# A change to a kernel

A Trainium2 kernel in raw Bass. Each change is traced through the code before it is run; then its result is given, and at the end why.

## The kernel

This version passes the check below. Parts that the changes do not touch are left out, as marked.

~~~python
from contextlib import ExitStack
import concourse.bass as bass
from concourse import mybir
P = 128
F = 128
HEADS, HD = 4, 32
J = 8
GE = J * P
U = 4
V = 8
C = 4
PN = 128
# ... lines 13 to 15 left out
XU = 4
B = 32
# ... lines 18 to 21 left out
H = P // 2
# ... lines 23 to 25 left out
ACT = mybir.ActivationFunctionType
AX = mybir.AxisListType
# ... lines 28 to 33 stand in the diff
    PAD = N + P
    PAD_SRC = -(-N // P) * P
    FULL, REST = E // GE, E % GE
    CH = [(k, min(P, G - k)) for k in range(0, G, P)]
    PADDED = [k for k, (g0, n) in enumerate(CH) if g0 + n > FULL]
    T = -(-N // NT)
    PN_LAST = (N - (T - 1) * NT) // C
    WINDOWS = -(-N // P)
    GU, GV = G // U, G // V
    GC = G + U
# ... lines 44 to 49 left out
    with ExitStack() as ctx:
        def sb(name, shape, dt=F32):
            return ctx.enter_context(nc.sbuf_tensor(name, shape, dt))
        def sem(name):
            return ctx.enter_context(nc.semaphore(name))
        def sems(name, n):
            return [sem(f"{name}{i}") for i in range(n)]
        def dram(name, shape, dt=F32):
            return nc.dram_tensor(name, shape, dt, kind="Internal").ap()
        table0 = dram("table0", [N + P, TW])
        score_dst = dram("score_dst", [N + P, 3 * HEADS], BF16)
        x1 = dram("x1", [N + P, F])
        late = dram("late", [N + P, F])
# ... lines 63 to 68 stand in the diff
        iota_b = sb("iota_b", [P, 2, B, J], BF16)
        iota_m = sb("iota_m", [P, 4, B])
        place = sb("place", [P, KH])
        dump = sb("dump", [P, J])
        dump_k = sb("dump_k", [P, J])
        ident = sb("ident", [P, P])
        ident_b = sb("ident_b", [P, P], BF16)
# ... lines 76 to 92 left out
        srcf = sb("srcf", [P, GC, J])
        dstf = sb("dstf", [P, GC, J])
        src_i = sb("src_i", [P, G + V, J], I32)
        key = sb("key", [P, GC, 2, J], BF16)
        pos = sb("pos", [P, GC, J])
        ends = sb("ends", [P, 4])
        base = sb("base", [P, G + 1])
        span = sb("span", [P, G + 1])
# ... lines 101 to 103 left out
        win = sb("win", [P, G + 1])
# ... lines 105 to 119 left out
        hot_t = sb("hot_t", [P, 2, J, P], BF16)
# ... lines 121 to 133 left out
        sidx = sb("sidx", [P, V, J], I32)
        sdw = sb("sdw", [P, U, 3 * HEADS], BF16)
        nodes_w = sb("nodes_w", [P, U, 2 * F])
        ea = sb("ea", [P, U, J * F])
# ... lines 138 to 144 stand in the diff
        lin = sb("lin", [P, J, HEADS])
        to_edge = sb("to_edge", [P, 2, GE])
        to_node = sb("to_node", [P, 2, GE])
        msg = sb("msg", [P, 2, GE])
# ... lines 149 to 159 stand in the diff
        hot_j = hot[:].rearrange("p t (j r b) -> p t j r b", j=J, r=4)
        to_edge_b = to_edge[:, 0, :].bitcast(BF16)[:, 0:GE]
        ab = rows[:].rearrange("p s j f -> p s (j f)")[:, :, 0:2 * C * 2 * F].rearrange(
            "p s (h c f) -> p s h c f", h=2, c=C)
        flat_gat = gat[:].rearrange("p s f -> p (s f)")
# ... lines 165 to 168 left out
        def fetched(v):
            return gat[:, v, :] if v < U else rows[:, v - U].rearrange("p j f -> p (j f)")[:, 0:J * TW]
        sums = [xn[:, k % XU, k // XU, :] for k in range(V)]
        table_of = [(h if h < 2 * V - 1 else 1) % 3 for h in range(2 * V)]
        iota_w = hot[:].rearrange("p t n -> p (t n)").bitcast(F32)[:, 0:U * 2 * H].rearrange("p (s a n) -> p s a n", s=U, a=2)
# ... lines 174 to 179 stand in the diff
        same = to_edge[:, 1, 0:2 * P].rearrange("p (h n) -> p h n", h=2)
        iota_u = msg[:, 1, 0:B * J]
# ... lines 182 to 184 left out
        consts, weights, w_ps, w_sb = sem("consts"), sem("weights"), sem("w_ps"), sem("w_sb")
        edges_in = sem("edges_in")
        prep_dve, prep_diag, prep_ps = sem("prep_dve"), sem("prep_diag"), sem("prep_ps")
        real_up, turned, idx_up = sem("real_up"), sem("turned"), sem("idx_up")
        hist_hot, hist_ps, hist_up, total_ps = sem("hist_hot"), sem("hist_ps"), sem("hist_up"), sem("total_ps")
        first_up, first_ps = sem("first_up"), sem("first_ps")
        counted_up, counted_ps = sem("counted_up"), sem("counted_ps")
        windows_known = sem("windows_known")
        tails = sem("tails")
        x_in = sems("x_in", XU)
        x_copied, t_stored = sem("x_copied"), sems("t_stored", XU)
        node_dve, node_var, node_std, node_xn = sem("node_dve"), sem("node_var"), sem("node_std"), sem("node_xn")
        node_rstd, node_scales, node_xd = sem("node_rstd"), sem("node_scales"), sem("node_xd")
        node_tp, node_ht, node_ps, half_up = sem("node_tp"), sem("node_ht"), sem("node_ps"), sem("half_up")
        node_out, scores_dve, scores_up = sem("node_out"), sem("scores_dve"), sem("scores_up")
        a_first, a_second, b_first, b_second = sem("a_first"), sem("a_second"), sem("b_first"), sem("b_second")
        nodes_done = sem("nodes_done")
# ... lines 202 to 209 stand in the diff
        acc_up, copied0 = sem("acc_up"), sem("copied0")
        x1_in, x1_st = sem("x1_in"), sem("x1_st")
        hot_up, turned_ps, turned_sb = sem("hot_up"), sem("turned_ps"), sem("turned_sb")
        counts_ps = sem("counts_ps")
        run_dve, digits_up = sem("run_dve"), sem("digits_up")
        equal_ps, earlier_up, places_ps, picked_up, pos_up = (
            sem("equal_ps"), sem("earlier_up"), sem("places_ps"), sem("picked_up"), sem("pos_up"))
        ea_in, bw_in = sems("ea_in", U), sems("bw_in", U)
        ea_tp, ea_t, z1_up, part_up = sem("ea_tp"), sem("ea_t"), sem("z1_up"), sem("part_up")
        dve1, sidx_up = sem("dve1"), sem("sidx_up")
        placed = sems("placed", U)
        all_placed = sem("all_placed")
        rows_in, aw_in = sems("rows_in", U), sems("aw_in", U)
        iota_up, to_node2, to_edge_ps, to_edge2 = sem("iota_up"), sem("to_node2"), sem("to_edge_ps"), sem("to_edge2")
# ... lines 224 to 231 stand in the diff
            return PN_LAST if isinstance(t, int) and t == T - 1 else PN
        def node_rows(table, t):
            return table[bass.ds(t * NT, used(t) * C), :].rearrange("(p c) f -> p (c f)", c=C)
        LAST, LC = 10, N * F // P // 10
        flat_rows = rows[:].rearrange("p s j f -> p (s j f)")
        flat_ea = ea[:].rearrange("p s f -> p (s f)")
        def last_rows(table, k):
            return table[k * (N // LAST):(k + 1) * (N // LAST), :].rearrange("r f -> (r f)").rearrange("(p e) -> p e", p=P)
        def sums_a(k):
            return flat_rows[:, k % 6 * LC:(k % 6 + 1) * LC]
        def sums_b(k):
            return (flat_ea if k % 2 else flat_gat)[:, k % 6 // 2 * LC:(k % 6 // 2 + 1) * LC]
        def sums_c(k):
            at = (to_node, to_edge, msg, xt, t0, hot)[k % 6]
            at = at[:].rearrange({3: "p a b -> p (a b)", 4: "p a b c -> p (a b c)"}[len(at.shape)])
# ... lines 247 to 252 stand in the diff
            sp.wait_ge(consts, N_PADS)
            for k, (g0, n) in enumerate(CH):
                full = max(0, min(n, FULL - g0))
                for s, arr in enumerate((src, dst)):
                    even = full // 16 * 16
                    sp.dma_start(prep_int(k)[0:even, s, :], arr[g0 * GE:(g0 + even) * GE].rearrange(
                        "(g e) -> g e", e=GE)).then_inc(edges_in, 16)
                    if even < full:
                        sp.dma_start(prep_int(k)[even:full, s, :], arr[(g0 + even) * GE:(g0 + full) * GE].rearrange(
                            "(g e) -> g e", e=GE)).then_inc(edges_in, 16)
                    else:
                        sp.sem_inc(edges_in, 16)
                    if REST and g0 <= FULL < g0 + n:
                        sp.dma_start(prep_int(k)[full:full + 1, s, 0:REST],
                                     arr[FULL * GE:E].rearrange("(g e) -> g e", g=1)).then_inc(edges_in, 16)
# ... lines 268 to 275 left out
            def load_nodes(layer, t, i, s):
                sp.wait_ge(node_xd, layer * T + t + 1)
                sp.wait_ge(node_xn, layer * T + t + 1)
                sp.dma_start(xt[0:used(t), s].rearrange("p c f -> p (c f)"),
                             node_rows(x1 if layer else x, t)).then_inc(x_in[s], 16)
            def nodes(layer):
                with sp.Fori(0, T // XU) as i:
# ... lines 283 to 285 left out
                if layer == 0:
                    for k in range(LAST):
                        sp.dma_start(last_rows(x1, k), last_rows(x, k)).then_inc(x_copied, 16)
                sp.wait_ge(nodes_done, layer + 1)
# ... lines 290 to 295 stand in the diff
                sp.sem_inc(past_waits, 1)
                with sp.Fori(0, GU) as i:
                    for table in (late, later):
# ... lines 299 to 306 stand in the diff
            sp.wait_ge(pass_done[0], 2 * passes + 1)
            sp.sem_inc(past_waits, 1)
            def load_edges(g, s, n):
                whole, part = n // J, n % J
                if n == GE:
                    whole, part = P // 2, J
                last = whole + (P // 2 if n == GE else 1)
# ... lines 314 to 319 left out
                if part:
                    sp.dma_start(ea[whole:last, s, 0:part * F], rows_of[whole * J:n, :].rearrange(
                        "(p j) f -> p (j f)", j=part)).then_inc(ea_in[s], 16)
# ... lines 323 to 328 stand in the diff
                sp.wait_ge(z1_up, 4 * (U * turn + s + 1))
                sp.sem_inc(past_waits, 1)
                first = window_start(g)
# ... lines 332 to 337 stand in the diff
                sp.sem_inc(past_waits, 1)
                for s in range(U):
                    load_window(w * GU, s, s)
                with sp.Fori(0, GU - 2) as i:
                    for s in range(U):
                        load_part(w * GU + i + 1, U * i + U + s, s, GE)
                for s in range(U):
                    g = G - U + s
                    load_part(w * GU + GU - 1, g, s, GE if g < FULL else REST if g == FULL else 0)
# ... lines 347 to 357 stand in the diff
                sp.dma_start(rows[:, s].rearrange("p (a j) f -> p a (j f)", a=2), parts[bass.ds(g * GE, GE), :].rearrange(
                    "(a p j) f -> p a (j f)", a=2, j=J // 2)).then_inc(rows_in[s], 16)
            with sp.Fori(0, passes2) as w:
                sp.wait_ge(pass_go[2], w + 1)
                sp.sem_inc(past_waits, 1)
                with sp.Fori(0, GU) as i:
                    for s in range(U):
                        sp.wait_ge(pre_up, 2 * (U * (w * GU + i) + s + 1))
                        load_rows(U * i + s, s)
                        for side in range(2):
                            first = sp.value_load(win_src_i[0:1, bass.ds(2 * (U * i + s) + side, 1)], min_val=0, max_val=N)
                            sp.dma_start(nodes_w[side * H:(side + 1) * H, s, :], table_a[bass.ds(first, H), :]).then_inc(
                                aw_in[s], 16)
                sp.sem_inc(pass_done[2], 1)
# ... lines 372 to 378 stand in the diff
                    sp.dma_start(last_rows(out, k - 5), sums_a(k - 5)).then_inc(out_st[(k - 5) % 6], 16)
            for k in range(LAST - 5, LAST):
# ... lines 381 to 387 stand in the diff
            def const(ins):
                step[0] += 1
# ... lines 390 to 432 left out
            for s in range(XU):
                at = N + P // XU * s
# ... lines 435 to 442 left out
            for k in range(4):
                at = E + k * per
# ... lines 445 to 448 left out
            def store_outs(layer, t, s):
# ... lines 450 to 456 left out
                else:
                    pool.wait_ge(b_second, 2 * t + 4)
                    pool.sem_inc(past_waits, 1)
# ... lines 460 to 462 left out
                    pool.sem_inc(past_waits, 1)
                    pool.dma_start(node_rows(table_a, t),
                                   ab[0:used(t), s, 0].rearrange("p c f -> p (c f)")).then_inc(t_stored[s], 16)
            def nodes(layer):
# ... lines 467 to 471 left out
                for s in range(XU):
                    pool.wait_ge(t_stored[s], 32 * (slot_rounds(s, layer + 1) + 1))
            nodes(0)
# ... lines 475 to 480 stand in the diff
            with pool.Fori(0, passes) as w:
                with pool.Fori(0, GV) as i:
                    for s in range(V):
                        pool.wait_ge(slot_up, w * G + V * i + s + 1)
                        pool.sem_inc(past_waits, 1)
# ... lines 486 to 492 left out
            with pool.Fori(0, passes) as w:
                with pool.Fori(0, GU) as i:
                    turn = pool.snap(w * GU + i)
                    for s in range(U):
                        q = U * turn + s
                        pool.wait_ge(sidx_up, q + 1)
# ... lines 499 to 536 left out
        def _(pe):
# ... lines 538 to 543 left out
            for c in range(4):
                mmi = pe.matmul(ps[:, 4 + c // 2, (c % 2) * P:(c % 2) * P + P], ones[:], diag[:, c, :],
# ... lines 546 to 549 left out
            for k, (g0, n) in enumerate(CH):
                for s in range(2):
                    pe.wait_ge(real_up, 2 * k + s + 1)
                    for j in range(J):
                        mmi = pe.transpose(ps[:, 4 * k + 2 * s + j // 4, (j % 4) * P:(j % 4) * P + n],
# ... lines 555 to 557 left out
            def node_turned(layer, t, s):
# ... lines 559 to 563 left out
                for c in range(C):
                    mmi = pe.transpose(tp[:, c * PN:(c + 1) * PN], xn[0:PN, s, c, :], ident[0:PN, 0:PN])
                mmi.then_inc(node_tp, 1)
            def node_products(layer, t, s):
# ... lines 568 to 572 left out
                for c in range(C):
# ... lines 574 to 576 left out
                    mmi = pe.matmul(ps[0:PN, c, 0:width], ht[:, s % 2, c * PN:(c + 1) * PN], wt[:, 0:width],
                                    start=True, stop=True)
                    if layer == 1 and c % 2 == 1:
                        mmi.then_inc(half_up, 1)
                if layer == 0:
                    mmi.then_inc(node_ps, 1)
            def nodes(layer):
                node_turned(layer, 0, 0)
                with pe.Fori(0, T // XU) as i:
                    for s in range(XU):
# ... lines 587 to 598 stand in the diff
            pe.matmul(ps[:, 0, :], zero_b[:, 0:P], zero_b[:, 0:2 * 2 * F], start=True, stop=False)
            with pe.Fori(0, GU) as i:
                for s in range(U):
                    pe.wait_ge(hist_hot, U * i + s + 1)
                    for h in range(2):
                        mmi = pe.matmul(ps[:, 0, 2 * F * h:2 * F * (h + 1)],
# ... lines 605 to 607 left out
                    mmi.then_inc(hist_ps, 1)
            pe.matmul(ps[:, 0, :], zero_b[:, 0:P], zero_b[:, 0:2 * 2 * F], start=False, stop=True).then_inc(hist_ps, 1)
            pe.wait_ge(hist_up, 1)
            for h in range(2):
                mmi = pe.matmul(ps[:, 1, 0:B], same[:, h, :], hist[:, h, :], start=(h == 0), stop=(h == 1))
            mmi.then_inc(total_ps, 1)
# ... lines 614 to 619 left out
            passes = pe.value_load(passes_i[0:1, 0, 2:3], min_val=1, max_val=WINDOWS)
            def find_places(s, q):
                pe.wait_ge(earlier_up, 2 * q + 2)
                for j in range(J):
                    at = ps[:, 4, F + j * B:F + (j + 1) * B]
                    pe.matmul(at, hot_t[:, s % 2, j, :], digits[:, s % 2, j, :], start=True, stop=False)
                    mmi = pe.matmul(at, earlier[:, j, :], ones_b[:], start=False, stop=True)
                mmi.then_inc(places_ps, 1)
            def turn_keys(s, q):
                pe.wait_ge(hot_up, q + 1)
                for j in range(J):
                    twice = hot_j[:, s, j].rearrange("p r b -> p (r b)")
                    pe.transpose(turned_b[:, j, :], twice, ident_b[:]).then_inc(turned_ps, 1)
                    mmi = pe.matmul(ps[:, 7, j * B:J * B], twice,
# ... lines 634 to 636 left out
            def sum_messages(s, q):
# ... lines 638 to 641 left out
                for j in range(J):
                    mmi = pe.matmul(out_ps, to_node[:, s % 2, j * P:(j + 1) * P],
                                    msg[:, s % 2, j * F:(j + 1) * F], start=(j == 0), stop=(j == J - 1))
                mmi.then_inc(acc_up, 1)
            def match_keys(s, q):
                pe.wait_ge(turned_sb, 2 * q + 2)
                for h in range(2):
                    pe.matmul(ps[:, 3 + 3 * h, :], ident_b[:], before_b[:].rearrange("p t n -> p (t n)"),
                              start=True, stop=False, skip_group_check=True)
                    for j in range(4 * h, 4 * h + 4):
                        mmi = pe.matmul(ps[:, 3 + 3 * h, (j % 4) * P:(j % 4 + 1) * P], hot_t[:, s % 2, j, :],
                                        hot_t[:, s % 2, j, :], start=False, stop=(j % 4 == 3), skip_group_check=True)
                    mmi.then_inc(equal_ps, 1)
            def by_dst_step(s, q, turn, w, first):
                if s > 0 or not first:
                    pe.wait_ge(digits_up, q)
                    turn_keys((s - 1) % U, q - 1)
                    sum_messages((s - 1) % U, q - 1)
# ... lines 660 to 676 stand in the diff
                    turn = pe.snap(w * GU + i + 1)
                    for s in range(U):
# ... lines 679 to 693 left out
            def turn_edges(s, q, turn):
                pe.wait_ge(ea_in[s], 32 * (turn + 1))
                for h in range(2):
                    pe.wait_ge(ea_t, 2 * q + h + 1)
                    for j in range(4 * h, 4 * h + 4):
# ... lines 699 to 707 stand in the diff
                    pe.wait_ge(part_up, 4 * q + k + 1)
                    for j in range(2 * k, 2 * k + 2):
                        z = ps[:, 4 + k, (j % 2) * 2 * F:(j % 2 + 1) * 2 * F]
                        pe.matmul(z, eat[:, s % 2, j // 4, (j % 4) * P:(j % 4 + 1) * P], w_edge[:],
                                  start=True, stop=False)
                        mmi = pe.matmul(z, to_edge[:, s % 2, j * P:(j + 1) * P], nodes_w[:, s, :],
# ... lines 714 to 733 stand in the diff
                for u in range(J // 2):
                    mmi = pe.transpose(ps[:, s % 2, u * P:(u + 1) * P], by_src[:, s, u].rearrange("p a n -> p (a n)"),
                                       ident[:])
                mmi.then_inc(to_edge_ps, 1)
            def add_sources(s, q, turn):
                pe.wait_ge(to_edge2, q + 1)
                pe.wait_ge(aw_in[s], 32 * (turn + 1))
                for u in range(J // 2):
                    if u % 2 == 0:
                        pe.wait_ge(pre_up, 2 * (U - 1) + 2 * q + u // 2 + 1)
                    for a in range(2):
                        mmi = pe.matmul(ps[:, 4 + u // 2 * 2 + a, (u % 2) * 2 * F:(u % 2 + 1) * 2 * F],
                                        to_edge[a * H:(a + 1) * H, s % 2, u * P:(u + 1) * P],
                                        nodes_w[a * H:(a + 1) * H, s, :], start=True, stop=True)
                        if u % 2 == 1:
                            mmi.then_inc(z2_up, 1)
            def sum_rows(s, q):
                pe.wait_ge(copied2, 2 * q + 2)
                pe.wait_ge(m_up, q + 3)
                for u in range(J // 2):
                    for a in range(2):
                        at = (u // 2 * 4 + 2 * a + u % 2) * F
                        mmi = pe.matmul(ps[a * H:(a + 1) * H, 2 + a, 0:F], by_src[:, s, u, a, :],
# ... lines 757 to 775 left out
        def _(act):
# ... lines 777 to 786 left out
            act.sem_inc(a_second, 2)
# ... lines 788 to 793 stand in the diff
                                     bias=eps[0:PN, :]).then_inc(node_std, 1)
# ... lines 795 to 803 left out
            def outs(layer, t, i, s):
                act.wait_ge(t_stored[s], 32 * (i + slot_rounds(s, layer) + 1))
# ... lines 806 to 840 left out
            passes = act.value_load(passes_i[0:1, 0, 2:3], min_val=1, max_val=WINDOWS)
# ... lines 842 to 919 left out
            with act.Fori(0, passes2) as w:
                act.wait_ge(pass_go[2], w + 1)
                act.sem_inc(past_waits, 1)
# ... lines 923 to 934 left out
            act.sem_inc(past_waits, 1)
            for k in range(LAST):
                if k >= 6:
                    act.wait_ge(both_added, k - 5)
                act.dma_start(sums_b(k), last_rows(late, k)).then_inc(both_in[k % 6], 16)
                act.dma_start(sums_c(k), last_rows(later, k)).then_inc(both_in[k % 6], 16)
# ... lines 941 to 946 stand in the diff
            dve.sem_inc(z1_up, 4 * U)
# ... lines 948 to 951 left out
            dve.sem_inc(sums_added, V - 2)
# ... lines 953 to 956 left out
            def link(ins):
                step[0] += 1
                ins.then_inc(prep_dve, 1)
                dve.wait_ge(prep_dve, step[0])
            dve.wait_ge(edges_in, 96 * len(CH))
            link(nc.vector.memset(ends[:], 0.0))
            for k, (g0, n) in enumerate(CH):
                for s in range(2):
# ... lines 965 to 970 stand in the diff
                link(nc.vector.tensor_reduce(ends[0:n, 2 + k:3 + k], prep_tmp[0:n], AX.X, ALU.max))
            link(nc.vector.tensor_tensor(ends[:, 2:4], ends[:, 2:4], ends[:, 0:2], ALU.subtract))
            dve.wait_ge(consts, N_CONST)
            for c in range(4):
                link(nc.vector.tensor_scalar(diag[:, c, :], ident[:], ends[:, c:c + 1], None, ALU.mult))
# ... lines 976 to 1048 left out
            def nodes(layer):
# ... lines 1050 to 1071 left out
                    split_scores(T - 1, (T - 1) % XU)
                if layer == 1:
# ... lines 1074 to 1094 stand in the diff
                                               rel[:, s % U, :].unsqueeze(2).to_broadcast([P, J, P]), ALU.is_equal)
            def dst_of(g):
                return dstf[:, bass.ds(g, 1), :].rearrange("p g j -> p (g j)")
            def next_gather(s, g):
                nc.vector.tensor_copy(sidx[:, s, :], src_i[:, bass.ds(g, 1), :].rearrange(
# ... lines 1100 to 1137 left out
            at, d = 1, 1
            while d < B:
                link(nc.vector.tensor_copy(total[:, 3 - at, 0:d], total[:, at, 0:d]))
                link(nc.vector.tensor_tensor(total[:, 3 - at, d:B], total[:, at, d:B], total[:, at, 0:B - d], ALU.add))
                at, d = 3 - at, 2 * d
# ... lines 1143 to 1169 left out
            passes = dve.value_load(passes_i[0:1, 0, 2:3], min_val=1, max_val=WINDOWS)
# ... lines 1171 to 1191 left out
            def messages(s, q, turn):
# ... lines 1193 to 1195 left out
                nc.vector.tensor_reduce(lin[:], ps[:, 4, SCORES:SCORES + J * 3 * HEADS].rearrange(
                    "p (j k h) -> p j h k", j=J, k=3), AX.X, ALU.add).then_inc(dve0, 1)
                dve.wait_ge(dve0, 3 * q + 1)
                nc.vector.tensor_tensor(lin[:], lin[:], row[:, :, F:TW], ALU.add).then_inc(dve0, 1)
                dve.wait_ge(dve0, 3 * q + 2)
                nc.vector.scalar_tensor_tensor(att, lin[:], SLOPE, lin[:], ALU.mult, ALU.max).then_inc(dve0, 1)
                dve.wait_ge(dve0, 3 * q + 3)
                nc.vector.tensor_tensor(
                    msg[:, s % 2, :].rearrange("p (j h d) -> p j h d", j=J, h=HEADS),
                    row[:, :, 0:F].rearrange("p j (h d) -> p j h d", h=HEADS),
                    att.unsqueeze(3).to_broadcast([P, J, HEADS, HD]), ALU.mult).then_inc(msgs0, 1)
            def add_sums(q):
                dve.wait_ge(acc_up, q + 1)
                dve.wait_ge(x1_in, 16 * (q + 1))
                nc.vector.tensor_tensor(x1o[:], ps[:, 4, 0:F], x1w[:], ALU.add).then_inc(copied0, 1)
            def by_dst_step(v, q, g, turn, w, first):
                f = q + w
                s = v % U
                last = v > 0 or not first
                if last:
# ... lines 1216 to 1223 stand in the diff
                    split_run((s - 1) % U, q - 1, w)
                one_hot(s, g).then_inc(hot_up, 1)
                dve.wait_ge(rel_up[0], f + 1)
                dve.wait_ge(copied0, q + 1)
                by_edge(s, iota_ps).then_inc(to_node0, 1)
                if last:
                    dve.wait_ge(expanded, U + q + 1)
                if v > 1 or not first:
                    dve.wait_ge(places_ps, q - 1)
# ... lines 1233 to 1235 left out
            with dve.Fori(0, passes) as w:
# ... lines 1237 to 1246 left out
                messages(V - 1, q - 1, w * GV + GV - 1)
                dve.wait_ge(msgs0, q)
                next_gather(V - 1, G - 1 + V)
                dve.wait_ge(counts_ps, q)
                split_run(U - 1, q - 1, w)
                dve.wait_ge(places_ps, q - 1)
                pick(U - 2, q - 2, G - 2)
# ... lines 1254 to 1294 stand in the diff
                dve.wait_ge(sum_up, q + 1)
                nc.vector.tensor_tensor(
                    by_src[:, s], iota_w[:, s].unsqueeze(1).to_broadcast([P, J // 2, 2, H]),
                    rows[:, s, :, 2 * F:2 * F + 1].rearrange("p (a u) o -> p u a o", a=2).to_broadcast([P, J // 2, 2, H]),
                    ALU.is_equal).then_inc(to_node2, 1)
            def add_rows(s, q, h):
                dve.wait_ge(z2_up, 4 * q + 2 * h + 10)
                nc.vector.tensor_tensor(
                    pre[:, s % 2, 4 * h:4 * h + 4, :].rearrange("p (a j) f -> p a j f", a=2),
                    ps[:, 4 + 2 * h:6 + 2 * h, :].rearrange("p a (j f) -> p a j f", j=2),
                    rows[:, s].rearrange("p (a h j) f -> p a h j f", a=2, h=2)[:, :, h, :, 0:2 * F], ALU.add).then_inc(pre_up, 1)
            def gated(s, q):
                dve.wait_ge(acts, 2 * q + 2)
                dve.wait_ge(sum_up, q + 3)
                nc.vector.scalar_tensor_tensor(
                    msg[:, s % 2, :].rearrange("p (j f) -> p j f", j=J), pre[:, s % 2, :, 0:F], 0.0, sig[:, s % 2],
                    ALU.max, ALU.mult).then_inc(m_up, 1)
# ... lines 1312 to 1319 left out
            with dve.Fori(0, passes2) as w:
# ... lines 1321 to 1330 left out
                    add_rows(U - 1, q - 1, h)
                gated(U - 2, q - 2)
# ... lines 1333 to 1340 stand in the diff
def kernel(**inputs):
    import numpy as _np
# ... lines 1343 to 1356 left out
~~~

## The check

Each version is built for the chip and then run in the instruction-level simulator with its race detector on. The run must end, and the outputs must be finite and agree with the reference within bounds. A version can fail by a data race, a semaphore race, a deadlock, NaN or inf, wrong values, a read of memory that it has not written, or a refusal by the build. The simulator fills memory that was never written with NaN and refuses most reads of bytes that still belong to an earlier tile.

## Change 1, to the kernel above

~~~diff
--- before.py
+++ after.py
@@ -28,6 +28,7 @@
 F32 = mybir.dt.float32
 BF16 = mybir.dt.bfloat16
 I32 = mybir.dt.int32
+I16 = mybir.dt.int16
 def gnn_kernel(nc, x, src, dst, edge_attr, W, a, W_weight, b_weight, W_gate, b_gate, out):
     N, E = x.shape[0], src.shape[0]
     G = -(-E // (GE * U)) * U
@@ -63,6 +64,7 @@
         later = dram("later", [N + P, F])
         table_a = dram("table_a", [N + P, 2 * F])
         table_b = dram("table_b", [N + P, 2 * F])
+        dst_rows = dram("dst_rows", [2 * P, GE], I16)
         parts = dram("parts", [(G + 1) * GE, YW])
         iota_n = sb("iota_n", [P, P])
         iota_p = sb("iota_p", [P, 1])
@@ -138,7 +140,6 @@
         gat = sb("gat", [P, U, J * TW])
         rows = sb("rows", [P, U, J, YW])
         rel = sb("rel", [P, U, J])
-        rel_b = sb("rel_b", [P, J], BF16)
         above = sb("above", [P, J])
         inside = sb("inside", [P, J])
         shift = sb("shift", [P, J])
@@ -149,11 +150,11 @@
         x1w = sb("x1w", [P, F])
         x1o = sb("x1o", [P, F])
         ps = ctx.enter_context(nc.psum_tensor("ps", [P, 8, 512], F32))
-        spread = ps[:, 0:2, :]
         iota_ps = ps[:, 5, 0:P]
         iota_m_ps = ps[:, 5, P + J * HEADS:P + J * HEADS + 2 * B]
         att = ps[:, 5, P:P + J * HEADS].rearrange("p (j h) -> p j h", j=J)
         tp = ps[:, 6, :]
+        numbers = span
         SCORES = F + J * B
         turned_b = ps[:, 2, :].bitcast(BF16).rearrange("p (j e) -> p j e", j=J)
         hot_r = hot[:].rearrange("p t (r b j) -> p t r b j", r=4, b=B)
@@ -174,6 +175,13 @@
         def prep_int(k):
             return rows[:, k].rearrange("p j f -> p (j f)")[:, 0:2 * GE].bitcast(I32).rearrange(
                 "p (s e) -> p s e", s=2)
+        def short_ids(k):
+            return gat[:, k, 0:GE // 2].bitcast(I16)
+        def ids0(s):
+            return to_edge[:, 1, s * GE // 2:(s + 1) * GE // 2].bitcast(I16)
+        def ids1(s):
+            at = hot_t[:].rearrange("p t j e -> p (t j e)") if s < 2 else key[:].rearrange("p g d j -> p (g d j)")
+            return at[:, s % 2 * GE:(s % 2 + 1) * GE].bitcast(I16)
         def prep_real(k, s):
             return ea[:, 2 * k + s, :]
         diag = to_edge[:, 0, 0:4 * P].rearrange("p (c n) -> p c n", c=4)
@@ -202,8 +210,9 @@
         past_waits = sem("past_waits")
         pass_dve = sems("pass_dve", 3)
         pass_go, pass_done = sems("pass_go", 3), sems("pass_done", 3)
-        rel_up, rel_b_up = sems("rel_up", 2), sems("rel_b_up", 2)
-        spread_up, to_edge_up = sems("spread_up", 2), sems("to_edge_up", 2)
+        rel_up, to_edge_up = sems("rel_up", 2), sems("to_edge_up", 2)
+        short_up, ids_stored = sem("short_up"), sem("ids_stored")
+        ids0_in, ids1_in = sems("ids0_in", 2), sems("ids1_in", U)
         slot_up, msgs0, expanded = sem("slot_up"), sem("msgs0"), sem("expanded")
         gathered, sdw_in = sems("gathered", V), sems("sdw_in", U)
         dve0, to_node0 = sem("dve0"), sem("to_node0")
@@ -224,8 +233,7 @@
         z2_up, pre_up, acts, m_up = sem("z2_up"), sem("pre_up"), sem("acts"), sem("m_up")
         sum_up, copied2 = sem("sum_up"), sem("copied2")
         zeroed, added, sums_added = sem("zeroed"), sems("added", 3), sem("sums_added")
-        both_in, out_st, both_added = sems("both_in", 6), sems("out_st", 6), sem("both_added")
-        late_added = sem("late_added")
+        both_in, out_st, both_added = sems("both_in", 6), x_in + sems("out_st", 2), sem("both_added")
         N_PADS, N_CONST = 1 + 2 * len(PADDED), 29 + 2 * len(PADDED)
         N_WEIGHT = 16 * (1 + 2 * HEADS + 6 + 2)
         def used(t):
@@ -247,6 +255,8 @@
             return (at.bitcast(F32) if k % 6 == 5 else at)[:, 0:LC]
         def slot_rounds(s, layer):
             return layer * (T // XU + (1 if s == 0 else 0))
+        def loaded(k):
+            return 16 * slot_rounds(k, 2) if k < XU else 0
         block = ctx.enter_context(nc.Block())
         @block.sync
         def _(sp):
@@ -290,6 +300,9 @@
             def window_start(g):
                 return sp.value_load(win_i[0:1, bass.ds(g, 1)], min_val=0, max_val=N)
             nodes(0)
+            sp.wait_ge(ids_stored, 16 * len(CH))
+            def load_ids(at, g, done):
+                sp.dma_start(at, dst_rows[bass.ds(g, 1), :].to_broadcast([P, GE])).then_inc(done, 16)
             passes = sp.value_load(passes_i[0:1, 0, 2:3], min_val=1, max_val=WINDOWS)
             with sp.Fori(0, passes) as w:
                 sp.wait_ge(pass_go[0], w + 1)
@@ -299,8 +312,11 @@
                         sp.dma_start(table[bass.ds(i * ZERO, ZERO), :].rearrange("(p c) f -> p (c f)", c=2),
                                      zeros[0:ZERO // 2, :]).then_inc(zeroed, 16)
                     for s in range(U):
+                        sp.wait_ge(to_edge_up[0], U * (w * GU + i) + s + 1)
+                        sp.sem_inc(past_waits, 1)
                         sp.wait_ge(expanded, U * (w * GU + i) + s + 1)
                         sp.sem_inc(past_waits, 1)
+                        load_ids(ids0(s % 2), U * i + s, ids0_in[s % 2])
                         first = window_start(U * i + s)
                         sp.dma_start(sdw[:, s, :], score_dst[bass.ds(first, P), :]).then_inc(sdw_in[s], 16)
                 sp.sem_inc(pass_done[0], 1)
@@ -323,6 +339,7 @@
                 else:
                     sp.sem_inc(ea_in[s], 16)
             for s in range(U):
+                load_ids(ids1(s), s, ids1_in[s])
                 load_edges(s, s, GE)
             nodes(1)
             def load_window(turn, g, s):
@@ -332,6 +349,7 @@
                 sp.dma_start(nodes_w[:, s, :], table_b[bass.ds(first, P), :]).then_inc(bw_in[s], 16)
             def load_part(turn, g, s, n):
                 load_window(turn, g, s)
+                load_ids(ids1(s), g, ids1_in[s])
                 load_edges(g, s, n)
             with sp.Fori(0, passes) as w:
                 sp.wait_ge(pass_go[1], w + 1)
@@ -347,11 +365,15 @@
                 for s in range(U):
                     sp.wait_ge(z1_up, 4 * (U * (w * GU + GU) + s + 1))
                     sp.sem_inc(past_waits, 1)
+                    load_ids(ids1(s), s, ids1_in[s])
                     load_edges(s, s, GE)
                 sp.sem_inc(pass_done[1], 1)
             passes2 = sp.value_load(passes_i[0:1, 1, 2:3], min_val=1, max_val=2 * WINDOWS)
             for s in range(U):
                 sp.wait_ge(ea_in[s], 32 * (passes * GU + 1))
+                sp.sem_inc(past_waits, 1)
+                sp.wait_ge(ids1_in[s], 16 * (passes * GU + 1))
+                sp.sem_inc(past_waits, 1)
             sp.sem_inc(past_waits, 1)
             sp.wait_ge(all_placed, 1)
             def load_rows(g, s):
@@ -372,7 +394,7 @@
             sp.wait_ge(pass_done[2], 2 * passes2 + 1)
             for k in range(LAST):
                 if k >= 6:
-                    sp.wait_ge(out_st[k % 6], 16 * (k // 6))
+                    sp.wait_ge(out_st[k % 6], 16 * (k // 6) + loaded(k % 6))
                 sp.dma_start(sums_a(k), last_rows(x1, k)).then_inc(both_in[k % 6], 16)
                 if k >= 5:
                     sp.wait_ge(both_added, k - 4)
@@ -381,7 +403,7 @@
                 sp.wait_ge(both_added, k + 1)
                 sp.dma_start(last_rows(out, k), sums_a(k)).then_inc(out_st[k % 6], 16)
             for k in range(6):
-                sp.wait_ge(out_st[k], 16 * len(range(k, LAST, 6)))
+                sp.wait_ge(out_st[k], 16 * len(range(k, LAST, 6)) + loaded(k))
         @block.gpsimd
         def _(pool):
             step = [0]
@@ -475,6 +497,7 @@
             pool.wait_ge(tails, 48)
             for s in range(U):
                 pool.wait_ge(placed[s], 32)
+            pool.wait_ge(ids_stored, 16 * len(CH))
             pool.wait_ge(windows_known, 1)
             passes = pool.value_load(passes_i[0:1, 0, 2:3], min_val=1, max_val=WINDOWS)
             pool.sem_inc(nodes_done, 1)
@@ -587,12 +610,6 @@
                         node_turned(layer, XU * i + s + 1, (s + 1) % XU)
                         node_products(layer, XU * i + s, s)
                 node_products(layer, T - 1, 0)
-            def spread_rel(phase, f):
-                pe.wait_ge(rel_b_up[phase], f)
-                for j in range(J):
-                    mmi = pe.matmul(spread[:, j // 4, (j % 4) * P:(j % 4 + 1) * P],
-                                    rel_b[:, j:j + 1].to_broadcast([P, P]), ident_b[:], start=True, stop=True)
-                mmi.then_inc(spread_up[phase], 1)
             nodes(0)
             pe.wait_ge(node_out, T + 1)
             zero_b = zeros[:].bitcast(BF16)
@@ -660,17 +677,15 @@
                     if s > 1 or not first:
                         pe.wait_ge(picked_up, q)
                         find_places((s - 2) % U, q - 2)
-                pe.wait_ge(to_edge_up[0], q + 1)
+                pe.wait_ge(to_edge_up[0], q + 3)
                 pe.wait_ge(sdw_in[s], 16 * (turn + 1))
                 for j in range(J):
                     mmi = pe.matmul(ps[:, 4, SCORES + j * 3 * HEADS:SCORES + (j + 1) * 3 * HEADS],
                                     to_edge_b[:, j * P:(j + 1) * P], sdw[:, s, :], start=True, stop=True)
                 mmi.then_inc(expanded, 1)
-                spread_rel(0, q + w + 2)
                 if s > 0 or not first:
                     match_keys((s - 1) % U, q - 1)
             with pe.Fori(0, passes) as w:
-                spread_rel(0, w * G + w + 1)
                 for s in range(U):
                     by_dst_step(s, w * G + s, w * GU, w, True)
                 with pe.Fori(0, GU - 1) as i:
@@ -699,9 +714,8 @@
                         mmi = pe.transpose(ps[:, 2 + h, (j % 4) * P:(j % 4 + 1) * P],
                                            ea[:, s, j * F:(j + 1) * F], ident[:])
                     mmi.then_inc(ea_tp, 1)
-            def edge_products(s, q, f, turn):
-                pe.wait_ge(to_edge_up[1], f + 1)
-                spread_rel(1, f + 2)
+            def edge_products(s, q, turn):
+                pe.wait_ge(to_edge_up[1], q + 1)
                 pe.wait_ge(bw_in[s], 16 * (turn + 1))
                 pe.wait_ge(ea_t, 2 * q + 4)
                 for k in range(4):
@@ -714,20 +728,19 @@
                                         start=False, stop=True)
                     mmi.then_inc(z1_up, 1)
             with pe.Fori(0, passes) as w:
-                spread_rel(1, w * G + w + 1)
                 turn_edges(0, w * G, w * GU)
                 with pe.Fori(0, GU - 1) as i:
                     turn = pe.snap(w * GU + i)
                     for s in range(U):
                         q = U * turn + s
                         turn_edges((s + 1) % U, q + 1, turn if s < U - 1 else turn + 1)
-                        edge_products(s, q, q + w, turn)
+                        edge_products(s, q, turn)
                 turn = pe.snap(w * GU + GU - 1)
                 for s in range(U):
                     q = U * turn + s
                     if s < U - 1:
                         turn_edges(s + 1, q + 1, turn)
-                    edge_products(s, q, q + w, turn)
+                    edge_products(s, q, turn)
             passes2 = pe.value_load(passes_i[0:1, 1, 2:3], min_val=1, max_val=2 * WINDOWS)
             def turn_over(s, q):
                 pe.wait_ge(to_node2, q + 1)
@@ -788,6 +801,9 @@
             act.sem_inc(ea_t, 2)
             act.sem_inc(part_up, 4)
             act.wait_ge(consts, N_CONST)
+            for k in range(len(CH)):
+                act.wait_ge(short_up, k + 1)
+                act.dma_start(dst_rows[k * P:(k + 1) * P, :], short_ids(k)).then_inc(ids_stored, 16)
             def root(n, s):
                 act.wait_ge(node_var, n + 1)
                 nc.scalar.activation(std[0:PN, s, :], mv[0:PN, s, :, 1], ACT.Sqrt,
@@ -941,6 +957,7 @@
         @block.vector
         def _(dve):
             dve.sem_inc(expanded, U)
+            dve.sem_inc(to_edge_up[0], 2)
             dve.sem_inc(node_xd, XU)
             dve.sem_inc(picked_up, 2)
             dve.sem_inc(digits_up, 1)
@@ -965,6 +982,7 @@
                     link(nc.vector.tensor_copy(prep_real(k, s).rearrange("g (j p) -> g p j", j=J),
                                                prep_int(k)[:, s, :].rearrange("g (p j) -> g p j", j=J)))
                     dve.sem_inc(real_up, 1)
+                nc.vector.tensor_copy(short_ids(k), prep_real(k, 1)).then_inc(short_up, 1)
                 e = prep_int(k)[0:n, 1, :]
                 link(nc.vector.tensor_reduce(ends[0:n, k:k + 1], e, AX.X, ALU.min))
                 link(nc.vector.scalar_tensor_tensor(prep_tmp[0:n], e, float(N), e, ALU.is_lt, ALU.mult))
@@ -1074,21 +1092,21 @@
                     node_outs(T - 1, T // XU, 0)
             def windows(phase, w, done):
                 to, to_i, at, step = (win_src, win_src_i, start_src, H) if phase == 2 else (win, win_i, start, P)
+                steps = 3 if phase == 2 else 4
                 dve.wait_ge(pass_done[phase], done)
                 nc.vector.tensor_scalar(to[:], at[:], float(N), None, ALU.min).then_inc(pass_dve[phase], 1)
-                dve.wait_ge(pass_dve[phase], 3 * w + 1)
+                dve.wait_ge(pass_dve[phase], steps * w + 1)
                 nc.vector.tensor_copy(to_i[:], to[:]).then_inc(pass_dve[phase], 1)
+                if phase < 2:
+                    nc.vector.tensor_scalar(numbers[:], to[:], iota_p[:], None, ALU.add).then_inc(pass_dve[phase], 1)
                 nc.vector.tensor_scalar(at[:], at[:], float(step), None, ALU.add).then_inc(pass_dve[phase], 1)
-                dve.wait_ge(pass_dve[phase], 3 * w + 3)
+                dve.wait_ge(pass_dve[phase], steps * w + steps)
                 dve.sem_inc(pass_go[phase], 1)
             def relative(phase, ids, g, s):
-                nc.vector.tensor_scalar(rel_b[:], ids, win[:, bass.ds(g, 1)], None, ALU.subtract).then_inc(
-                    rel_b_up[phase], 1)
                 nc.vector.tensor_scalar(rel[:, s % U, :], ids, win[:, bass.ds(g, 1)], None, ALU.subtract).then_inc(
                     rel_up[phase], 1)
-            def by_node(to):
-                return nc.vector.tensor_scalar(to, spread.rearrange("p b n -> p (b n)"), iota_p[:],
-                                               None, ALU.is_equal)
+            def by_node(to, ids, g):
+                return nc.vector.tensor_scalar(to, ids, numbers[:, bass.ds(g, 1)], None, ALU.is_equal)
             def by_edge(s, iota):
                 return nc.vector.tensor_tensor(to_node[:, s % 2, :].rearrange("p (j n) -> p j n", j=J),
                                                iota.unsqueeze(1).to_broadcast([P, J, P]),
@@ -1216,8 +1234,8 @@
                     messages((v - 1) % V, q - 1, turn if v > 0 else turn - 1)
                     dve.wait_ge(msgs0, q)
                     next_gather((v - 1) % V, g - 1 + V)
-                dve.wait_ge(spread_up[0], f + 1)
-                by_node(to_edge_b).then_inc(to_edge_up[0], 1)
+                dve.wait_ge(ids0_in[v % 2], 16 * (V // 2 * turn + v // 2 + 1))
+                by_node(to_edge_b, ids0(v % 2), g).then_inc(to_edge_up[0], 1)
                 relative(0, dst_of(g + 1), g + 1, s + 1)
                 if last:
                     dve.wait_ge(counts_ps, q)
@@ -1254,41 +1272,43 @@
                 add_sums(q - 1)
                 dve.wait_ge(places_ps, q)
                 pick(U - 1, q - 1, G - 1)
-                dve.wait_ge(spread_up[0], (w + 1) * (G + 1))
             nodes(1)
             link(nc.vector.tensor_copy(start[:], base[:]))
+            def numbers_step(s, q, g, turn, last):
+                at = rel[:, s, :]
+                dve.wait_ge(rel_up[1], q + 1)
+                nc.vector.tensor_scalar(above[:], at, 0.0, None, ALU.is_ge).then_inc(dve1, 1)
+                dve.wait_ge(to_edge_up[1], q + 1)
+                nc.vector.tensor_tensor(shift[:], pos[:, bass.ds(g, 1), :].rearrange("p g j -> p (g j)"),
+                                        dump_k[:], ALU.subtract).then_inc(dve1, 1)
+                if not last:
+                    relative(1, dst_of(g + 1), g + 1, s + 1)
+                dve.wait_ge(dve1, 4 * q + 1)
+                nc.vector.scalar_tensor_tensor(inside[:], at, float(P), above[:], ALU.is_lt, ALU.mult).then_inc(dve1, 1)
+                dve.wait_ge(dve1, 4 * q + 3)
+                nc.vector.tensor_tensor(shift[:], shift[:], inside[:], ALU.mult).then_inc(dve1, 1)
+                dve.wait_ge(placed[s], 16 * J * turn + 32)
+                nc.vector.tensor_copy(rows[:, s, :, 2 * F:2 * F + 1].rearrange("p j o -> p (j o)"),
+                                      srcf[:, bass.ds(g, 1), :].rearrange("p g j -> p (g j)"))
+                dve.wait_ge(dve1, 4 * q + 4)
+                nc.vector.tensor_tensor(sidx[:, s, :], shift[:], dump[:], ALU.add).then_inc(sidx_up, 1)
+                if not last:
+                    dve.wait_ge(ids1_in[(s + 1) % U], 16 * ((turn + 1 if s == U - 1 else turn) + 1))
+                    dve.wait_ge(z1_up, 4 * U + 4 * q)
+                    by_node(to_edge[:, (s + 1) % 2, :], ids1((s + 1) % U), g + 1).then_inc(to_edge_up[1], 1)
             with dve.Fori(0, passes) as w:
                 windows(1, w, w + 1)
                 relative(1, dst_of(0), 0, 0)
-                dve.wait_ge(spread_up[1], w * G + w + 1)
-                by_node(to_edge[:, 0, :]).then_inc(to_edge_up[1], 1)
+                dve.wait_ge(ids1_in[0], 16 * (w * GU + 1))
+                by_node(to_edge[:, 0, :], ids1(0), 0).then_inc(to_edge_up[1], 1)
                 dve.wait_ge(nodes_done, 2)
-                with dve.Fori(0, GU) as i:
+                with dve.Fori(0, GU - 1) as i:
                     turn = dve.snap(w * GU + i)
                     for s in range(U):
-                        q = U * turn + s
-                        g = U * i + s
-                        f = q + w
-                        at = rel[:, s, :]
-                        dve.wait_ge(rel_up[1], f + 1)
-                        nc.vector.tensor_scalar(above[:], at, 0.0, None, ALU.is_ge).then_inc(dve1, 1)
-                        dve.wait_ge(to_edge_up[1], f + 1)
-                        nc.vector.tensor_tensor(shift[:], pos[:, bass.ds(g, 1), :].rearrange("p g j -> p (g j)"),
-                                                dump_k[:], ALU.subtract).then_inc(dve1, 1)
-                        relative(1, dst_of(g + 1), g + 1, s + 1)
-                        dve.wait_ge(dve1, 4 * q + 1)
-                        nc.vector.scalar_tensor_tensor(inside[:], at, float(P), above[:], ALU.is_lt,
-                                                       ALU.mult).then_inc(dve1, 1)
-                        dve.wait_ge(dve1, 4 * q + 3)
-                        nc.vector.tensor_tensor(shift[:], shift[:], inside[:], ALU.mult).then_inc(dve1, 1)
-                        dve.wait_ge(placed[s], 16 * J * turn + 32)
-                        nc.vector.tensor_copy(rows[:, s, :, 2 * F:2 * F + 1].rearrange("p j o -> p (j o)"),
-                                              srcf[:, bass.ds(g, 1), :].rearrange("p g j -> p (g j)"))
-                        dve.wait_ge(dve1, 4 * q + 4)
-                        nc.vector.tensor_tensor(sidx[:, s, :], shift[:], dump[:], ALU.add).then_inc(sidx_up, 1)
-                        dve.wait_ge(spread_up[1], f + 2)
-                        dve.wait_ge(z1_up, 4 * U + 4 * q)
-                        by_node(to_edge[:, (s + 1) % 2, :]).then_inc(to_edge_up[1], 1)
+                        numbers_step(s, U * turn + s, U * i + s, turn, False)
+                turn = dve.snap(w * GU + GU - 1)
+                for s in range(U):
+                    numbers_step(s, U * turn + s, G - U + s, turn, s == U - 1)
             def compare(s, q, turn):
                 dve.wait_ge(rows_in[s], 16 * (turn + 1))
                 dve.wait_ge(iota_up, q + 1)
@@ -1333,8 +1353,7 @@
                 gated(U - 1, q - 1)
             for k in range(LAST):
                 dve.wait_ge(both_in[k % 6], 48 * (k // 6 + 1))
-                nc.vector.tensor_tensor(sums_b(k), sums_b(k), sums_c(k), ALU.add).then_inc(late_added, 1)
-                dve.wait_ge(late_added, k + 1)
+                link(nc.vector.tensor_tensor(sums_b(k), sums_b(k), sums_c(k), ALU.add))
                 nc.vector.tensor_tensor(sums_a(k), sums_a(k), sums_b(k), ALU.add).then_inc(both_added, 1)
 _INS = ["x", "src", "dst", "edge_attr_128", "L0_gnn_W", "L0_gnn_a", "L1_gnn_W_weight", "L1_gnn_b_weight",
         "L1_gnn_W_gate", "L1_gnn_b_gate"]
~~~

### Trace

1. Hunks in order.
- `I16`, DRAM `dst_rows [2P, GE]`. `rel_b` and `spread` (PSUM banks 0 and 1) go. `numbers = span`.
- New views: `short_ids(k)` in `gat`, `ids0(s)` in `to_edge[:, 1]`, `ids1(s)` in `hot_t` (s<2) and `key` (s≥2).
- Semaphores: `rel_b_up`, `spread_up`, `late_added` go. `short_up`, `ids_stored`, `ids0_in`, `ids1_in` come. `out_st` becomes `x_in` plus two.
- SP: `load_ids` in passes 0 and 1, more waits, offsets `loaded(k)`.
- Pool: waits `ids_stored`. PE: `spread_rel` and its calls go, and the `to_edge_up` counts change. ACT: stores `dst_rows`.
- DVE: short copy, four-step `windows`, new `by_node`, `numbers_step`, and `link` in the last loop.

2. Sizes. `ids0(s)` takes 512 fp32 words, which is 1024 int16, so two views fill `to_edge[:, 1]`. `to_edge_b` is 1024 bf16 in `to_edge[:, 0]`, so the two are disjoint. `hot_t` has 2·8·128 = 2048 bf16: `ids1(0)` is `hot_t[:, 0]` and `ids1(1)` is exactly `hot_t[:, 1]`. `key` has 16·GC elements and needs 2048, so GC ≥ 128. `ends` with two columns per kind points to two chunks, so G > 128, and the view fits. No constant for E is printed.

3. Contents of `dst_rows`. `prep_real` is filled with `"g (j p) -> g p j"` from `"g (p j)"`, so column j·P+p holds edge p·J+j. The removed spread put `rel_b[p, j]` at the same column. Thus `by_node` compares `ids[e]` with `win + partition`, as the old `rel == iota_p` did. Does int16 hold the ids? The largest sentinel seen is `PAD = N + P`, and N is not printed. Nothing printed contradicts the fit. The copy reads `prep_real(k, 1)` after a `link`, and ACT waits `short_up, k + 1`. SP and Pool wait `ids_stored, 16 * len(CH)`, so the row reads, and the Pool gathers that follow its wait, come after the stores.

4. `ids0` ring. `to_edge_up[0]` starts at 2. For q=0 and 1 SP waits 1 and 2 and goes at once; q=2 waits 3, reached by `by_node(0)`. Each slot therefore has one load in flight. DVE at v=0, turn 0 waits 16; v=2 waits 32; v=0, turn 1 waits 16·(4+1)=80, the fifth load of slot 0. PE waits `q + 3` = 2 plus q+1 products. Does the first load strike `same`? `pass_go[0]` comes from DVE after the totals that use `total_ps`. This order looks sound. The last load of a pass is consumed by step G-1.

5. `numbers`. In phase 0 and 1 each pass makes four increments, and the wait is `4w + 4`. `to` is read for `numbers` after `4w + 1`. `span` is F32 `[P, G+1]`, and index g ≤ G-1 lies within it. Whether `span` is read after `windows(0)` is in left-out lines.

6. Phase 1 counts. `rel_up[1]` gets 1 + (G-1) = G per pass, so `q + 1` fits. `to_edge_up[1]` also gets G. `ids1_in[s]`: the first load gives 16, which DVE awaits for turn 0; `load_part` adds GU-1 and the tail one more. SP's final 16·(passes·GU+1) agrees. Reuse of a slot: `load_window` waits `4 * (U * turn + s + 1)` with 4U preset, so the product of the previous turn is done, and that product followed its `by_node`. At a new pass, `by_node(to_edge[:, 0])` follows `pass_done[1]`, which SP raises after all z1 products (4U + 4G). That closes the overwrite.

7. Tail. `out_st[0..3]` reuse `x_in`. Each tile of two layers adds 16, so the offset is 16·slot_rounds(k, 2), and k=6 waits 16 above it. `link` uses `prep_dve` and Python's `step`, and the loop is unrolled. Both agree. The DVE operands are int16, bf16 and fp32 in SBUF with a `[P,1]` scalar, which the Trainium skill allows.

8. PE without `spread_rel(1, ...)`. Formerly the first PE work of phase 1 waited on a DVE instruction after `nodes(1)`. Now `turn_edges(0, w * G, w * GU)` writes banks 2 and 3 after `ea_in[0]` and `ea_t`. `ea_t` is preset to 2, and the edge load is issued before SP's `nodes(1)`. The layer-1 products also write banks 0 to 3. Is there a wait on the last tile's readers? It would stand in the left-out lines 679 to 693, so this stays open.

9. First fill of `ids1`. SP runs `wait_ge(pass_done[0], 2 * passes + 1)` and then `load_ids(ids1(s), s, ids1_in[s])`, before its `nodes(1)`. No other SP wait stands between. Who still reads `hot_t`? PE's last `match_keys` and `find_places` of pass 0 read `hot_t[:, 1]`, since s=3.

10. What raises `pass_done[0]`? SP raises one count per pass, after `expanded, U*(...)+s+1`. With U preset, at q=G-1 this shows only G-U expansions. It also waits `to_edge_up[0]` = G, which shows `by_node(G-3)`. Neither shows the end of `find_places(G-1)`. The other count comes from a left-out line of another engine. The DVE tail is printed and has no `pass_done` increment: `pick(U - 2)`, `add_sums(q - 1)`, `wait_ge(places_ps, q)`, `pick(U - 1)`.

11. Can the other count carry the order? A natural source is the finished store of `x1o`, which follows `copied0` from `add_sums(q - 1)`. That instruction stands before `wait_ge(places_ps, q)`. It needs `acc_up` of group G-1, which PE raises in `sum_messages`; in the printed step that comes before `match_keys` of the same group and before its `find_places`. So this chain covers `places_ps` only up to q-1: `hot_t[:, 0]` and `key` are covered, `hot_t[:, 1]` is not. The consumer's later wait on `ids1_in[1]` does not order the DMA's write after PE's read.

12. Could the gap be harmless in time? The store's completion usually outlasts one `find_places`, yet a timing gap is not an order, and the Trainium skill says that engines synchronise only through semaphores. The left-out increment could follow `places_ps`; no printed line shows it.

13. Weighing. Counts, shapes and ring reuse agree. The riskiest new access is the DMA into `ids1(1)` = `hot_t[:, 1]`, against PE's last reads in pass 0. No printed line orders the two. Second comes the loss of PE's wait before banks 2 and 3. Both would be data races, the `hot_t` one first. The unseen increment keeps a pass well possible, but the forecast is a data race.

Verdict before the run: it fails with a data race (chance of passing: 48 in 100).

### Result

The version failed with a data race.

~~~text
RaceCondition: Single-core race (core 0)
WRITE(hot_t) without proper synchronization with prior op READ(hot_t) which is PE instruction #12710, but this WRITE is only synchronized with PE instructions through #12709. The current op is SDMA packets on HWDGE queue of SP (qSPDynamicHW) engines 0,1,2,3,4,5,6,7,8,9,10,11,12,13,14,15 (#576 on engine 0).
Prior Instruction I-3267 :  PE Matmult wait:S[earlier_up]>=R[PE_tmp_3248] out=[dt.float32@ps_set+2176:[[4096, 128], [1, 32]]] in=[dt.bfloat16@digits_set+256:[[512, 128], [1, 32]], dt.bfloat16@hot_t_set+1024:[[2048, 128], [1, 128]]] start_tensor_calc=True stop_tensor_calc=False tile_size=(128, 128) tile_position=(0, 0) 
Current Instruction I-318 :  SP DMACopy out=[dt.int16@hot_t_set+1024:[[2048, 128], [1, 1024]]] in=[dt.int16@dst_rows_set+1024:[[0, 128], [1, 1024]]] queue=qSPDynamicHW mode=Copy oob_is_err=True cce_op=AluOpType.bypass single_packet=False ant_dge_precooked=True  update:S[ids1_in1]+=16
~~~

## Trying a fix

Steps 9 to 11 found this fault. The SP write at `hot_t_set+1024` is `ids1(1)`; PE #12710, waiting on `earlier_up`, is the `j=0` product of the last `find_places`. SP needs the final `places_ps`, not another ring count. The PE wait lost in step 8 is restored too.

~~~diff
--- before.py
+++ after.py
@@ -339,4 +339,6 @@
                 else:
                     sp.sem_inc(ea_in[s], 16)
+            sp.wait_ge(places_ps, passes * G)
+            sp.sem_inc(past_waits, 1)
             for s in range(U):
                 load_ids(ids1(s), s, ids1_in[s])
@@ -728,4 +730,5 @@
                                         start=False, stop=True)
                     mmi.then_inc(z1_up, 1)
+            pe.wait_ge(nodes_done, 2)
             with pe.Fori(0, passes) as w:
                 turn_edges(0, w * G, w * GU)
~~~

`find_places` adds one per group, and the DVE tail waits for the same total, so `passes * G` is reachable and covers the last reads of `hot_t`. The `nodes_done` wait on PE puts the second layer's stores before phase 1; DVE already waits for that count, so a deadlock is unlikely. Left-out readers of `key` or of `span` after `windows` could still race. Chance of passing: 77 in 100.

The patched version passed the check.

The run confirms that the added waits remove the reported race; the patched version was not run on a chip. The `places_ps` wait cures it, but also holds back `load_edges` and the other `ids1` fills. "The PE wait lost in step 8 is restored" is false: the lost wait was on `rel_b_up[1]`. The `nodes_done` wait is new order, rests on guessed left-out lines, and no run tested it alone or showed a need.

## Why change 1 failed

The rule comes from the skill pages: engines are ordered only through semaphores. A DMA may refill a buffer only when waits, direct or in a chain, order it after the last reads by other engines, and `places_ps` rises on the last matmul of each `find_places`. Before the change, the printed code had no DMA write to `hot_t` there. A chip could overwrite the matrix before the matmul reads it; the timing there is not run.

The trace in hindsight. Steps 9 to 11 decided it. Step 11 guessed the left-out source of the second `pass_done[0]` count; the message settles that the count does not cover the read, which closes the doubt in step 12. The patched version puts a PE wait where step 8 had its doubt about banks 2 and 3, so its pass does not settle that doubt. It keeps the code behind step 5's doubt about `span` and step 3's about the int16 range; neither tripped the check there. On a chip they are not run.

To carry over. When a change lets a DMA refill a buffer left over from an earlier phase, find the last reader on every engine, the final pipelined group included, and check that some wait before the refill, direct or through a chain, follows that reader's completion. A phase-end semaphore serves only if it carries that order; here the patch waits on `places_ps` as well.
